# Input-load batching in the first table pass, and moving the third table's staging and bias to the Vector engine

A Trainium2 kernel in raw Bass, reviewed for correctness before it was run.

## The reference

~~~python
import numpy as np
import jax
import jax.numpy as jnp
def _softmax(x, axis=-1):
    return jax.nn.softmax(x, axis=axis)
def _gelu(x):
    return jax.nn.gelu(x, approximate=True)
def _silu(x):
    return jax.nn.silu(x)
def _sigmoid(x):
    return jax.nn.sigmoid(x)
def _layernorm(x, axis=-1, eps=1e-05):
    m = jnp.mean(x, axis=axis, keepdims=True)
    v = jnp.var(x, axis=axis, keepdims=True)
    return (x - m) / jnp.sqrt(v + eps)
def _scatter_add(tgt, idx, src, axis=0):
    return tgt.at[idx].add(src)
def _segment_sum(src, seg, n):
    return jax.ops.segment_sum(src, seg, n)
kernel_name = 'mk_gnn_resnorm_d2_gnn_r16_6e7d3a'
def setup_inputs(seed: int=0):
    np.random.seed(seed)
    _w = jnp.asarray
    def _rec_inputs():
        import jax
        import jax.numpy as jnp
        _gk = jax.random.key(seed)
        x = -0.0006008 + 1.001 * jax.random.normal(jax.random.fold_in(_gk, 1), (6250, 256), jnp.float32)
        src = jax.random.randint(jax.random.fold_in(_gk, 2), (100000,), 0, 6250, jnp.int32)
        dst = jnp.minimum((6250 * jax.random.uniform(jax.random.fold_in(_gk, 3), (100000,)) ** 2.0).astype(jnp.int32), 99999)
        _o = jnp.argsort(dst, stable=True)
        src = src[_o]
        dst = dst[_o]
        edge_attr_64 = -9.77346e-05 + 0.999888 * jax.random.normal(jax.random.fold_in(_gk, 12), (100000, 64), jnp.float32)
        return (x, src, dst, edge_attr_64)
    x, src, dst, edge_attr_64 = _rec_inputs()
    def _L0_gnn_setup():
        import jax, jax.numpy as jnp
        import numpy as np
        N_NODES = 625
        N_EDGES = 20000
        D = 256
        key = jax.random.key(seed)
        k1, k2, k3, k4, k5 = jax.random.split(key, 5)
        x = jax.random.normal(k1, (N_NODES, D), dtype=jnp.float32)
        src = jax.random.randint(k2, (N_EDGES,), 0, N_NODES, dtype=jnp.int32)
        dst = jax.random.randint(k3, (N_EDGES,), 0, N_NODES, dtype=jnp.int32)
        s = 1.0 / np.sqrt(D)
        theta_w = jax.random.uniform(k4, (D, D), jnp.float32, -s, s)
        theta_b = jnp.zeros((D,), jnp.float32)
        phi_w = jax.random.uniform(k5, (D, D), jnp.float32, -s, s)
        phi_b = jnp.zeros((D,), jnp.float32)
        return {'x': x, 'src': src, 'dst': dst, 'theta_w': theta_w, 'theta_b': theta_b, 'phi_w': phi_w, 'phi_b': phi_b}
    _L0_gnn_all = _L0_gnn_setup()
    _L0_gnn_in = {k: v for k, v in _L0_gnn_all.items() if k in ('theta_w', 'theta_b', 'phi_w', 'phi_b')}
    del _L0_gnn_all
    def _L1_gnn_setup():
        import jax, jax.numpy as jnp
        import numpy as np
        N_NODES = 3125
        N_EDGES = 50000
        FEAT = 256
        EDIM = 64
        OUT = 256
        key = jax.random.key(seed)
        ks = jax.random.split(key, 12)
        s_in = 1.0 / np.sqrt(FEAT)
        s_u = 1.0 / np.sqrt(OUT + EDIM)
        s_ro = 1.0 / np.sqrt(OUT)
        return {'x': jax.random.normal(ks[0], (N_NODES, FEAT), jnp.float32), 'he': jax.random.normal(ks[1], (N_EDGES, EDIM), jnp.float32), 'src': jax.random.randint(ks[2], (N_EDGES,), 0, N_NODES, jnp.int32), 'dst': jax.random.randint(ks[3], (N_EDGES,), 0, N_NODES, jnp.int32), 'W_in': jax.random.normal(ks[4], (FEAT, OUT), jnp.float32) * s_in, 'b_in': jnp.zeros((OUT,), jnp.float32), 'W_u0': jax.random.normal(ks[5], (OUT + EDIM, OUT), jnp.float32) * s_u, 'b_u0': jnp.zeros((OUT,), jnp.float32), 'W_u1': jax.random.normal(ks[6], (OUT + EDIM, OUT), jnp.float32) * s_u, 'b_u1': jnp.zeros((OUT,), jnp.float32), 'W_ro': jax.random.normal(ks[7], (OUT, OUT), jnp.float32) * s_ro, 'b_ro': jnp.zeros((OUT,), jnp.float32)}
    _L1_gnn_all = _L1_gnn_setup()
    _L1_gnn_in = {k: v for k, v in _L1_gnn_all.items() if k in ('W_in', 'b_in', 'W_u0', 'b_u0', 'W_u1', 'b_u1', 'W_ro', 'b_ro')}
    del _L1_gnn_all
    return {'x': x, 'src': src, 'dst': dst, 'edge_attr_64': edge_attr_64, 'L0_gnn_theta_w': _L0_gnn_in['theta_w'], 'L0_gnn_theta_b': _L0_gnn_in['theta_b'], 'L0_gnn_phi_w': _L0_gnn_in['phi_w'], 'L0_gnn_phi_b': _L0_gnn_in['phi_b'], 'L1_gnn_W_in': _L1_gnn_in['W_in'], 'L1_gnn_b_in': _L1_gnn_in['b_in'], 'L1_gnn_W_u0': _L1_gnn_in['W_u0'], 'L1_gnn_b_u0': _L1_gnn_in['b_u0'], 'L1_gnn_W_u1': _L1_gnn_in['W_u1'], 'L1_gnn_b_u1': _L1_gnn_in['b_u1'], 'L1_gnn_W_ro': _L1_gnn_in['W_ro'], 'L1_gnn_b_ro': _L1_gnn_in['b_ro']}
def reference(x, src, dst, edge_attr_64, L0_gnn_theta_w, L0_gnn_theta_b, L0_gnn_phi_w, L0_gnn_phi_b, L1_gnn_W_in, L1_gnn_b_in, L1_gnn_W_u0, L1_gnn_b_u0, L1_gnn_W_u1, L1_gnn_b_u1, L1_gnn_W_ro, L1_gnn_b_ro):
    import jax
    import jax.numpy as jnp
    def _L0_gnn_ref(x, src, dst, theta_w, theta_b, phi_w, phi_b):
        import jax, jax.numpy as jnp
        import numpy as np
        N_NODES = 625
        N_EDGES = 20000
        D = 256
        x_src = x[src]
        x_dst = x[dst]
        theta_x = (x_dst - x_src) @ theta_w.T + theta_b
        phi_x = x_src @ phi_w.T + phi_b
        e = jax.nn.relu(theta_x + phi_x)
        out = jax.ops.segment_max(e, dst, num_segments=x.shape[0])
        return jnp.where(jnp.isfinite(out), out, 0.0)
    def _L1_gnn_ref(x, he, src, dst, W_in, b_in, W_u0, b_u0, W_u1, b_u1, W_ro, b_ro):
        import jax, jax.numpy as jnp
        import numpy as np
        N_NODES = 3125
        N_EDGES = 50000
        FEAT = 256
        EDIM = 64
        OUT = 256
        n = x.shape[0]
        hv = x @ W_in + b_in
        deg = jax.ops.segment_sum(jnp.ones_like(dst, jnp.float32), dst, num_segments=n)
        has_in = (deg > 0)[:, None]
        for W, b in ((W_u0, b_u0), (W_u1, b_u1)):
            m = jnp.concatenate([hv[src], he], axis=-1)
            m = jax.nn.relu(m @ W + b)
            msg = jax.ops.segment_max(m, dst, num_segments=n)
            hv = jnp.where(has_in, msg + hv, hv)
        return jax.nn.relu(hv @ W_ro + b_ro)
    x = _layernorm(x + _L0_gnn_ref(x, src, dst, L0_gnn_theta_w, L0_gnn_theta_b, L0_gnn_phi_w, L0_gnn_phi_b), axis=-1)
    x = _layernorm(x + _L1_gnn_ref(x, edge_attr_64, src, dst, L1_gnn_W_in, L1_gnn_b_in, L1_gnn_W_u0, L1_gnn_b_u0, L1_gnn_W_u1, L1_gnn_b_u1, L1_gnn_W_ro, L1_gnn_b_ro), axis=-1)
    return x
_drawn_inputs = setup_inputs
def setup_inputs(seed=0):
    import zlib
    import numpy as np
    out = dict(_drawn_inputs(seed))
    spreads = {'L0_gnn_theta_b': (0.0, 0.1),
     'L0_gnn_phi_b': (0.0, 0.1),
     'L1_gnn_b_in': (0.0, 0.1),
     'L1_gnn_b_u0': (0.0, 0.1),
     'L1_gnn_b_u1': (0.0, 0.338),
     'L1_gnn_b_ro': (0.0, 0.315)}
    factors = {}
    for name, (base, spread) in spreads.items():
        noise = np.random.default_rng([zlib.crc32(name.encode()), seed]).standard_normal(out[name].shape)
        drawn = base * np.exp(spread * noise) if base else spread * noise
        out[name] = jnp.asarray(drawn.astype(out[name].dtype))
    for name, factor in factors.items():
        out[name] = (out[name] * factor).astype(out[name].dtype)
    return out
~~~

## The kernel before

This version passed the check below.

~~~python
import concourse.bass as bass
from concourse import mybir
from concourse.alu_op_type import AluOpType as ALU
from contextlib import ExitStack
P = 128
NODES, EDGES, D, ED = 6250, 100000, 256, 64
KH = D // P
BODY = 16
TURNS = -(-EDGES // (P * BODY))
STEPS = TURNS * BODY
SLOTS = P * STEPS
CH = 4
NCH = BODY // CH
PAIRS = BODY // 2
BANKS = 4
HALF = BODY // 2
TILES = -(-NODES // P)
GT = 7
GROUPS = TILES // GT
NPAD = TILES * P
ROUNDS = 3
EPS = 1e-5
LOWEST = -3.0e38
FAR = 1 << 20
NONE_LOW, NONE_ZERO, SPARE = SLOTS, SLOTS + 1, SLOTS + 2
QSTEPS = 12
NORM_STEPS = 3 * GT + 1
CONV, IN, NEXT0, NEXT1, OUT = range(5)
assert GROUPS * GT == TILES and TURNS == TILES
def gnn_kernel(nc, a):
    f32, bf16, i32 = mybir.dt.float32, mybir.dt.bfloat16, mybir.dt.int32
    ACT = mybir.ActivationFunctionType
    tables = [nc.dram_tensor(f"table{r}", [NPAD, D], f32, kind="Internal").ap() for r in range(ROUNDS)]
    runs = nc.dram_tensor("runs", [SPARE + P, D], f32, kind="Internal").ap()
    runs_by_part = runs[0:SLOTS, :].rearrange("(p t) f -> p t f", p=P)
    x1T = nc.dram_tensor("x1T", [P, TILES * D], f32, kind="Internal").ap()
    halves = lambda w: w.rearrange("(h k) o -> k h o", h=KH)
    ctx = ExitStack()
    with ctx:
        def sb(name, shape, dt=f32):
            return ctx.enter_context(nc.sbuf_tensor(name, shape, dt))
        def sem(name):
            return ctx.enter_context(nc.semaphore(name))
        x_sb = sb("x_sb", [P, TILES, D])
        hv_sb = sb("hv_sb", [P, TILES, D])
        gath = sb("gath", [P, BODY, D])
        hist = sb("hist", [P, BODY, D])
        he_sb = sb("he_sb", [P, NCH, CH // 2 * P])
        src_sb = sb("src_sb", [P, STEPS], i32)
        dst_i = sb("dst_i", [P, STEPS], i32)
        dst_f = sb("dst_f", [P, STEPS + 1])
        keep = sb("keep", [P, STEPS])
        lift = sb("lift", [P, STEPS])
        idx_ring = sb("idx_ring", [P, BODY], i32)
        end_low = sb("end_low", [P, TILES], i32)
        end_zero = sb("end_zero", [P, TILES], i32)
        fix_from = sb("fix_from", [P, 1], i32)
        fix_to = sb("fix_to", [P, 1], i32)
        fix_rows = sb("fix_rows", [P, D])
        fix_T = sb("fix_T", [P, KH, P])
        lastrow = sb("lastrow", [P, P])
        lastrow_i = sb("lastrow_i", [P, P], i32)
        joins = sb("joins", [P, P])
        joins_lift = sb("joins_lift", [P, P])
        w_theta = sb("w_theta", [P, KH, D])
        w_phi = sb("w_phi", [P, KH, D])
        w_diff = sb("w_diff", [P, KH, D])
        w_in = sb("w_in", [P, KH, D])
        w_inT = sb("w_inT", [P, KH, D])
        w_n0 = sb("w_n0", [P, KH, D])
        w_in_n0 = sb("w_in_n0", [P, KH, D])
        w_n1 = sb("w_n1", [P, KH, D])
        w_ro = sb("w_ro", [P, KH, D])
        w_e = [sb(f"w_e{r}", [P, 2 * D]) for r in range(2)]
        b_in_col = sb("b_in_col", [P, KH])
        b_in_cols = sb("b_in_cols", [P, KH, P])
        b_full = sb("b_full", [P, 5, D])
        b_add = sb("b_add", [P, D])
        b_parts = sb("b_parts", [P, 5, D], bf16)
        rest = sb("rest", [P, 5, D])
        part = [sb(f"part{n}", [P, 5, D], bf16) for n in range(3)]
        row_is = sb("row_is", [P, 3])
        ones_bf = sb("ones_bf", [P, P], bf16)
        none_rows = sb("none_rows", [1, 2 * D])
        ident = sb("ident", [P, P])
        col_no = sb("col_no", [P, P])
        part_no = sb("part_no", [P, 1])
        node_no = sb("node_no", [P, 1])
        bounds = sb("bounds", [P, 2])
        next_i = sb("next_i", [P, 2], i32)
        next_f = sb("next_f", [P, 2])
        onehot = sb("onehot", [P, P])
        above = sb("above", [P, P])
        junk = sb("junk", [P, STEPS])
        counts = sb("counts", [P, 3])
        found = sb("found", [P, 4])
        at_end = sb("at_end", [P, 4])
        back_T = sb("back_T", [P, D])
        stats = sb("stats", [P, GT, nc.vector.BN_STATS_DIM])
        mv = sb("mv", [P, GT, nc.vector.BN_AGGR_DIM])
        std = sb("std", [P, GT])
        rstd = sb("rstd", [P, GT])
        eps_col = sb("eps_col", [P, 1])
        work = [gath[:, k, :] for k in range(GT)]
        xT_ring = [gath[:, GT + k, :] for k in range(GT)]
        normal = [gath[:, GT + k, :] for k in range(GT)]
        turned = [hist[:, k, :] for k in range(GT)]
        staged = [hist[:, GT + k, :] for k in range(GT)]
        assert 2 * GT < BODY
        edge_ps = ctx.enter_context(nc.psum_tensor("edge_ps", [P, BANKS, 2 * D], f32))
        side_ps = ctx.enter_context(nc.psum_tensor("side_ps", [P, 4, 2 * D], f32))
        product_ps = [edge_ps[:, k // 2, (k % 2) * D:(k % 2 + 1) * D] for k in range(GT)]
        turned_ps = [side_ps[:, k // 2, (k % 2) * D:(k % 2 + 1) * D] for k in range(GT)]
        tile_pairs = [(k, min(k + 2, GT)) for k in range(0, GT, 2)]
        WRITES = 16 * len(tile_pairs)
        pair_end = [min(k - k % 2 + 2, GT) for k in range(GT)]
        query_ps = side_ps[:, 0:2, :].rearrange("p b f -> p (b f)")
        back_ps = side_ps[:, 2, 0:D]
        cleared = sem("cleared")
        conv_loaded = sem("conv_loaded")
        w_loaded = sem("w_loaded")
        x_loaded = sem("x_loaded")
        none_written = sem("none_written")
        consts_made = sem("consts_made")
        setup_step = sem("setup_step")
        weights_mult = sem("weights_mult")
        xT_landed = [sem(f"xT_landed{k}") for k in range(GT)]
        staged_written = sem("staged_written")
        waits_met = sem("waits_met")
        idx_ready = sem("idx_ready")
        gathered = [sem(f"gathered{q}") for q in range(PAIRS)]
        he_loaded = [sem(f"he_loaded{c}") for c in range(NCH)]
        pair_summed = sem("pair_summed")
        state_done = sem("state_done")
        stored = [sem(f"stored{c}") for c in range(NCH)]
        query = sem("query")
        dst_rows = sem("dst_rows")
        back_loaded = sem("back_loaded")
        back_product = sem("back_product")
        back_kept = sem("back_kept")
        fix_turned = sem("fix_turned")
        fix_scanned = sem("fix_scanned")
        fix_back = sem("fix_back")
        fix_read = sem("fix_read")
        fix_joined = sem("fix_joined")
        fix_written = sem("fix_written")
        row_landed = [sem(f"row_landed{k}") for k in range(GT)]
        norm_step = sem("norm_step")
        std_ready = sem("std_ready")
        normed = sem("normed")
        x1_kept = sem("x1_kept")
        tile_made = sem("tile_made")
        x1T_written = sem("x1T_written")
        tile_turned = sem("tile_turned")
        turned_out = sem("turned_out")
        product = sem("product")
        product_out = sem("product_out")
        conv_loads = [(w_theta[:, :, :], halves(a["theta_wT"])), (w_phi[:, :, :], halves(a["phi_wT"]))]
        weight_loads = [
            (src_sb[:, :], a["src"]), (dst_i[:, :], a["dst"]),
            (next_i[0:P - 1, 0:1], a["dst"][1:P, 0:1]), (next_i[0:P - 1, 1:2], a["dst"][1:P, STEPS - 1:STEPS]),
            (lastrow_i[:, :], a["dst_last"].partition_broadcast(P)),
            (w_inT[:, :, :], halves(a["W_inT"])), (w_n0[:, :, :], halves(a["W_u0"][0:D, :])),
            (b_in_col[:, :], a["b_in"].rearrange("(h k) -> k h", h=KH)),
            (rest[:, CONV, :], a["theta_b"].partition_broadcast(P)), (b_add[:, :], a["phi_b"].partition_broadcast(P)),
            (rest[:, NEXT0, :], a["b_u0"].partition_broadcast(P)),
            (b_full[:, IN, :], a["b_in"].partition_broadcast(P)),
            (b_full[:, NEXT1, :], a["b_u1"].partition_broadcast(P)),
            (b_full[:, OUT, :], a["b_ro"].partition_broadcast(P)),
            (w_in[:, :, :], halves(a["W_in"])), (w_n1[:, :, :], halves(a["W_u1"][0:D, :])),
            (w_ro[:, :, :], halves(a["W_ro"])),
        ] + [(w_e[r][ED * s:ED * (s + 1), D * s:D * (s + 1)], a[f"W_u{r}"][D:D + ED, :])
             for r in range(2) for s in range(2)]
        CLEARS = 3
        setup_at = {}
        def of_tile(t, g, k):
            return t[:, bass.ds(g * GT + k, 1), :].rearrange("p a f -> p (a f)")
        def of_group(t, g):
            return t[:, bass.ds(g * GT, GT), :]
        block = ctx.enter_context(nc.Block())
        @block.vector
        def _(dve):
            done = [0]
            V = nc.vector
            def after():
                dve.wait_ge(setup_step, done[0])
            def step(ins):
                ins.then_inc(setup_step, 1)
                done[0] += 1
            dve.sem_inc(state_done, 2 * BANKS)
            dve.sem_inc(query, 1)
            dve.sem_inc(back_kept, 1)
            V.memset(next_i[:, :], FAR).then_inc(cleared, 1)
            V.memset(w_e[0][:, :], 0.0).then_inc(cleared, 1)
            V.memset(w_e[1][:, :], 0.0).then_inc(cleared, 1)
            step(V.memset(none_rows[:, 0:D], LOWEST))
            step(V.memset(none_rows[:, D:], 0.0))
            setup_at["none rows"] = done[0]
            dve.wait_ge(conv_loaded, 16 * len(conv_loads))
            step(V.tensor_tensor(w_diff[:, :, :], w_phi[:, :, :], w_theta[:, :, :], ALU.subtract))
            setup_at["conv weights"] = done[0]
            step(V.memset(hist[:, BODY - 1, :], 0.0))
            step(V.memset(ones_bf[:, :], 1.0))
            step(V.memset(eps_col[:, :], EPS))
            dve.wait_ge(consts_made, 2)
            step(V.tensor_scalar(ident[:, :], col_no[:, :], part_no[:, 0:1], None, ALU.is_equal))
            for n in range(3):
                step(V.tensor_scalar(row_is[:, n:n + 1], part_no[:, :], float(n), None, ALU.is_equal))
            dve.wait_ge(w_loaded, 16 * len(weight_loads))
            for h in range(KH):
                step(V.tensor_copy(b_in_cols[:, h, :], b_in_col[:, h:h + 1].to_broadcast([P, P])))
            setup_at["b_in columns"] = done[0]
            step(V.tensor_copy(dst_f[:, 0:STEPS], dst_i[:, :]))
            step(V.tensor_scalar(dst_f[:, STEPS:], part_no[:, :], float(STEPS), None, ALU.mult))
            step(V.tensor_copy(next_f[:, :], next_i[:, :]))
            step(V.tensor_copy(lastrow[:, :], lastrow_i[:, :]))
            step(V.memset(keep[:, 0:1], 0.0))
            step(V.memset(joins[:, 0:1], 0.0))
            after()
            step(V.tensor_tensor(keep[:, 1:], dst_f[:, 1:STEPS], dst_f[:, 0:STEPS - 1], ALU.is_equal))
            step(V.tensor_tensor(joins[:, 1:], lastrow[:, 1:], lastrow[:, 0:P - 1], ALU.is_equal))
            step(V.tensor_copy(bounds[:, 0:1], dst_f[:, 0:1]))
            step(V.tensor_copy(bounds[:, 1:2], next_f[:, 0:1]))
            after()
            step(V.memset(bounds[0:1, 0:1], 0.0))
            step(V.tensor_scalar(lift[:, :], keep[:, :], 1.0, -LOWEST, ALU.subtract, ALU.mult))
            step(V.tensor_scalar(joins_lift[:, :], joins[:, :], 1.0, -LOWEST, ALU.subtract, ALU.mult))
            step(V.tensor_copy(node_no[:, :], part_no[:, :]))
            after()
            def pick_rows(q, along):
                dve.wait_ge(query, QSTEPS * q + 1)
                V.tensor_scalar(above[:, :], along, bounds[:, 0:1], None, ALU.is_ge).then_inc(query, 1)
                dve.wait_ge(query, QSTEPS * q + 2)
                V.scalar_tensor_tensor(onehot[:, :], along, bounds[:, 1:2], above[:, :], ALU.is_lt,
                                       ALU.mult).then_inc(query, 1)
            def find_ends(q, nodes, at_low, at_zero, by):
                dve.wait_ge(dst_rows, q + 1)
                n = [QSTEPS * q + 3]
                def then(ins):
                    ins.then_inc(query, 1)
                    n[0] += 1
                def earlier():
                    dve.wait_ge(query, n[0])
                then(V.tensor_scalar(junk[:, :], query_ps[:, 0:STEPS], nodes, 0.0, ALU.is_le, ALU.add,
                                     accum_out=counts[:, 0:1]))
                earlier()
                then(V.tensor_scalar(junk[:, :], query_ps[:, 0:STEPS], nodes, 0.0, ALU.is_lt, ALU.add,
                                     accum_out=counts[:, 1:2]))
                then(V.tensor_scalar(counts[:, 2:3], counts[:, 0:1], query_ps[:, STEPS:STEPS + 1], -1.0, ALU.add, ALU.add))
                earlier()
                then(V.tensor_tensor(found[:, 0:1], counts[:, 0:1], counts[:, 1:2], ALU.is_gt))
                for m, (none, at) in enumerate(((NONE_LOW, at_low), (NONE_ZERO, at_zero))):
                    then(V.tensor_scalar(found[:, 1 + m:2 + m], counts[:, 2:3], float(none), None, ALU.subtract))
                earlier()
                for m, (none, at) in enumerate(((NONE_LOW, at_low), (NONE_ZERO, at_zero))):
                    then(V.tensor_scalar(at, found[:, 1 + m:2 + m], found[:, 0:1], float(none), ALU.mult, ALU.add))
                then(V.tensor_scalar(bounds[:, :], bounds[:, :], by, None, ALU.subtract))
                then(V.tensor_scalar(node_no[:, :], node_no[:, :], by, None, ALU.add))
            pick_rows(0, lastrow[:, :])
            find_ends(0, dst_f[:, STEPS - 1:STEPS], at_end[:, 0:1], at_end[:, 1:2], 0.0)
            dve.wait_ge(query, QSTEPS + 1)
            step(V.tensor_copy(fix_from[:, :], at_end[:, 0:1]))
            step(V.tensor_tensor(at_end[:, 2:3], dst_f[:, STEPS - 1:STEPS], next_f[:, 1:2], ALU.not_equal))
            step(V.tensor_scalar(at_end[:, 3:4], part_no[:, :], float(SPARE), None, ALU.add))
            after()
            step(V.tensor_tensor(at_end[:, 0:1], at_end[:, 0:1], at_end[:, 3:4], ALU.subtract))
            after()
            step(V.scalar_tensor_tensor(fix_to[:, :], at_end[:, 0:1], at_end[:, 2:3], at_end[:, 3:4], ALU.mult, ALU.add))
            setup_at["rows to fix"] = done[0]
            dve.wait_ge(weights_mult, 1)
            step(V.tensor_copy(w_in_n0[:, :, :], side_ps[:, 2:4, 0:D]))
            step(V.tensor_tensor(b_full[:, NEXT0, :], side_ps[:, 2, D:], rest[:, NEXT0, :], ALU.add))
            step(V.tensor_tensor(b_full[:, CONV, :], rest[:, CONV, :], b_add[:, :], ALU.add))
            after()
            step(V.tensor_copy(part[0][:, :, :], b_full[:, :, :]))
            after()
            step(V.tensor_tensor(rest[:, :, :], b_full[:, :, :], part[0][:, :, :], ALU.subtract))
            after()
            step(V.tensor_copy(part[1][:, :, :], rest[:, :, :]))
            after()
            step(V.tensor_tensor(rest[:, :, :], rest[:, :, :], part[1][:, :, :], ALU.subtract))
            after()
            step(V.tensor_copy(part[2][:, :, :], rest[:, :, :]))
            step(V.tensor_scalar(b_parts[:, :, :], part[0][:, :, :], row_is[:, 0:1], None, ALU.mult))
            for m in (1, 2):
                after()
                step(V.scalar_tensor_tensor(b_parts[:, :, :], part[m][:, :, :], row_is[:, m:m + 1], b_parts[:, :, :],
                                            ALU.mult, ALU.add))
            setup_at["all"] = done[0]
            def edge_maxima(r, i):
                for j in range(BODY):
                    if r == 0 and j == HALF:
                        pick_rows(i + 1, col_no[:, :])
                    if j % CH == 0:
                        dve.wait_ge(stored[j // CH], (r * TURNS + i + 1) * 16)
                    if j % 2 == 0:
                        dve.wait_ge(pair_summed, (r * TURNS + i) * PAIRS + j // 2 + 1 + PAIRS)
                    dve.wait_ge(state_done, (r * TURNS + i) * BODY + j + 2 * BANKS)
                    fresh = lift if r == 0 else keep
                    V.scalar_tensor_tensor(hist[:, j, :], hist[:, (j - 1) % BODY, :], fresh[:, bass.ds(i * BODY + j, 1)],
                                           edge_ps[:, (j // 2) % BANKS, (j % 2) * D:(j % 2 + 1) * D],
                                           ALU.add if r == 0 else ALU.mult, ALU.max).then_inc(state_done, 1)
                if r == 0:
                    find_ends(i + 1, node_no[:, 0:1], end_low[:, bass.ds(i, 1)], end_zero[:, bass.ds(i, 1)], float(P))
                if r < 2:
                    dve.wait_ge(back_product, r * TILES + i + 2)
                    V.tensor_copy(hv_sb[:, bass.ds(i, 1), :].rearrange("p a f -> p (a f)"), back_ps).then_inc(back_kept, 1)
            def join_runs(r):
                dve.wait_ge(fix_turned, r + 1)
                for h in range(KH):
                    V.tensor_tensor_scan(fix_T[:, h, :], (joins_lift if r == 0 else joins)[:, :],
                                         side_ps[:, 0, h * P:(h + 1) * P], 0.0,
                                         ALU.add if r == 0 else ALU.mult, ALU.max).then_inc(fix_scanned, 1)
                dve.wait_ge(fix_back, r + 1)
                dve.wait_ge(fix_read, 16 * (r + 1))
                V.tensor_tensor(fix_rows[:, :], side_ps[:, 1, 0:D], fix_rows[:, :], ALU.max).then_inc(fix_joined, 1)
            def layer_norm(n, g, tiles, summed):
                base = NORM_STEPS * (n * GROUPS + g)
                def statistics(k):
                    dve.wait_ge(norm_step, base + max(2 * k, 1))
                    V.bn_stats(stats[:, k, :], tiles[k]).then_inc(norm_step, 1)
                for k in range(GT):
                    summed(k).then_inc(norm_step, 1)
                    if k > 0:
                        statistics(k - 1)
                statistics(GT - 1)
                dve.wait_ge(norm_step, base + 2 * GT)
                dve.sem_inc(waits_met, 1)
                for k in range(GT):
                    V.bn_aggr(mv[:, k, :], stats[:, k, :]).then_inc(norm_step, 1)
                dve.wait_ge(std_ready, n * GROUPS + g + 1)
                V.reciprocal(rstd[:, :], std[:, :]).then_inc(norm_step, 1)
                dve.wait_ge(norm_step, base + 3 * GT + 1)
                if n == 0:
                    dve.wait_ge(turned_out, (g + 1) * GT)
                    if not isinstance(g, int):
                        dve.wait_ge(x1_kept, g)
                else:
                    dve.wait_ge(staged_written, WRITES * (ROUNDS * GROUPS + g))
                for k in range(GT):
                    V.tensor_scalar(normal[k], tiles[k], mv[:, k, 0:1], rstd[:, k:k + 1], ALU.subtract,
                                    ALU.mult).then_inc(normed, 1)
            def conv_sums(g):
                if not isinstance(g, int):
                    dve.wait_ge(normed, g * GT)
                def summed(k):
                    dve.wait_ge(row_landed[k], 16 * (g + 1))
                    return V.scalar_tensor_tensor(work[k], of_tile(hv_sb, g, k), 0.0, of_tile(x_sb, g, k), ALU.max, ALU.add)
                layer_norm(0, g, work, summed)
            def out_sums(g):
                dve.wait_ge(normed, TILES + g * GT)
                dve.wait_ge(x1_kept, GROUPS)
                def summed(k):
                    dve.wait_ge(product, ROUNDS * TILES + g * GT + pair_end[k] + GT)
                    return V.scalar_tensor_tensor(staged[k], product_ps[k], 0.0, of_tile(x_sb, g, k), ALU.max, ALU.add)
                layer_norm(1, g, staged, summed)
            for r in range(ROUNDS):
                with dve.Fori(0, TURNS) as i:
                    edge_maxima(r, i)
                join_runs(r)
                if r == 0:
                    dve.wait_ge(x_loaded, 16 * TILES)
                    conv_sums(0)
                    with dve.Fori(1, GROUPS) as g:
                        conv_sums(g)
                if r == 2:
                    with dve.Fori(0, GROUPS) as g:
                        out_sums(g)
        @block.sync
        def _(sp):
            for c in range(NCH):
                sp.sem_inc(stored[c], 16)
            sp.sem_inc(x1T_written, 16)
            for to, of in conv_loads:
                sp.dma_start(to, of).then_inc(conv_loaded, 16)
            sp.wait_ge(cleared, CLEARS)
            for to, of in weight_loads:
                with nc.allow_non_contiguous_dma("small layouts"):
                    sp.dma_start(to, of).then_inc(w_loaded, 16)
            def write_table(r, g):
                for k, end in tile_pairs:
                    sp.wait_ge(product_out, (r * GROUPS + g) * GT + end + GT)
                    sp.dma_start(tables[r][bass.ds((g * GT + k) * P, (end - k) * P), :].rearrange("(k p) f -> p k f", p=P),
                                 hist[:, GT + k:GT + end, :]).then_inc(staged_written, 16)
            def store_runs(r, i):
                if r == 0:
                    sp.dma_start(x_sb[:, bass.ds(i, 1), :].rearrange("p a f -> p (a f)"),
                                 a["x"][bass.ds(i * P, P), :]).then_inc(x_loaded, 16)
                for c in range(NCH):
                    sp.wait_ge(state_done, (r * TURNS + i) * BODY + (c + 1) * CH + 2 * BANKS)
                    sp.dma_start(runs_by_part[:, bass.ds(i * BODY + c * CH, CH), :],
                                 hist[:, c * CH:(c + 1) * CH, :]).then_inc(stored[c], 16)
            def write_x1T(g):
                sp.wait_ge(turned_out, (g + 1) * GT + GT)
                sp.dma_start(x1T[:, bass.ds(g * GT * D, GT * D)],
                             hist[:, 0:GT, :].rearrange("p k f -> p (k f)")).then_inc(x1T_written, 16)
            with sp.Fori(0, GROUPS) as g:
                write_table(0, g)
            sp.wait_ge(setup_step, setup_at["none rows"])
            sp.dma_start(runs[NONE_LOW:NONE_ZERO + 1, :].rearrange("a f -> (a f)").unsqueeze(0),
                         none_rows[:, :]).then_inc(none_written, 16)
            with sp.Fori(0, TURNS) as i:
                store_runs(0, i)
            with sp.Fori(0, GROUPS) as g:
                write_x1T(g)
                write_table(1, g)
            with sp.Fori(0, TURNS) as i:
                store_runs(1, i)
            with sp.Fori(0, GROUPS) as g:
                write_table(2, g)
            with sp.Fori(0, TURNS) as i:
                store_runs(2, i)
            def write_out(g, k, end, rows):
                sp.wait_ge(normed, (GROUPS + g) * GT + end)
                sp.dma_start(a["out"][bass.ds((g * GT + k) * P, (end - k) * P), :].rearrange("(k p) f -> p k f", p=P)
                             if rows == P else a["out"][NODES - rows:NODES, :],
                             gath[:, GT + k:GT + end, :] if rows == P else normal[k][0:rows, :]).then_inc(staged_written, 16)
            with sp.Fori(0, GROUPS - 1) as g:
                for k, end in tile_pairs:
                    write_out(g, k, end, P)
            for k, end in tile_pairs:
                write_out(GROUPS - 1, k, end, P if end < GT else NODES - (TILES - 1) * P)
            sp.wait_ge(staged_written, WRITES * GROUPS * (ROUNDS + 1))
        @block.gpsimd
        def _(pool):
            nc.gpsimd.iota(col_no[:, :], [[1, P]], base=0, channel_multiplier=0,
                           allow_small_or_imprecise_dtypes=True).then_inc(consts_made, 1)
            nc.gpsimd.iota(part_no[:, :], [[0, 1]], base=0, channel_multiplier=1,
                           allow_small_or_imprecise_dtypes=True).then_inc(consts_made, 1)
            with pool.Fori(0, GROUPS) as g:
                for k in range(GT):
                    pool.wait_ge(product, g * GT + k + 1)
                    pool.dma_start(xT_ring[k], a["xT"][:, bass.ds((g * GT + k) * D, D)]).then_inc(xT_landed[k], 16)
            def gather_edges(r, i):
                for c in range(NCH):
                    if c % (NCH // 2) == 0:
                        pool.wait_ge(idx_ready, (r * TURNS + i) * 2 + c // (NCH // 2) + 1)
                    pool.wait_ge(pair_summed, (r * TURNS + i) * PAIRS + (c + 1) * CH // 2)
                    pool.sem_inc(waits_met, 1)
                    for j in range(c * CH, (c + 1) * CH):
                        pool.indirect_dma_start(gath[:, j, :], None, tables[r],
                                                bass.IndirectOffsetOnAxis(idx_ring[:, j:j + 1], 0)).then_inc(gathered[j // 2], 16)
            def join_partitions(r):
                for c in range(NCH):
                    pool.wait_ge(stored[c], 16 * (TURNS * (r + 1) + 1))
                if r == 0:
                    pool.wait_ge(setup_step, setup_at["rows to fix"])
                pool.indirect_dma_start(fix_rows[:, :], None, runs[0:SLOTS, :],
                                        bass.IndirectOffsetOnAxis(fix_from[:, 0:1], 0)).then_inc(fix_read, 16)
                pool.wait_ge(fix_joined, r + 1)
                pool.indirect_dma_start(runs, bass.IndirectOffsetOnAxis(fix_to[:, 0:1], 0), fix_rows[:, :],
                                        None).then_inc(fix_written, 16)
            def add_maxima(r):
                pool.wait_ge(fix_written, 16 * (r + 1))
                pool.wait_ge(back_kept, (r + 1) * TILES + 1 if r < 2 else 2 * TILES + 1)
                if r == 0:
                    pool.wait_ge(none_written, 16)
                    pool.wait_ge(query, QSTEPS * (TILES + 1) + 1)
                for t in range(TILES):
                    if t >= GT:
                        pool.wait_ge(row_landed[t % GT], 16 * (r * GROUPS + t // GT))
                    rows = (end_low if r == 0 else end_zero)[:, t:t + 1]
                    pool.indirect_dma_start(hv_sb[:, t, :], None, runs[0:SPARE, :], bass.IndirectOffsetOnAxis(rows, 0),
                                            compute_op=ALU.add).then_inc(row_landed[t % GT], 16)
            for r in range(ROUNDS):
                pool.wait_ge(staged_written, WRITES * GROUPS * (r + 1))
                if r == 1:
                    pool.wait_ge(x1_kept, GROUPS)
                with pool.Fori(0, TURNS) as i:
                    gather_edges(r, i)
                join_partitions(r)
                add_maxima(r)
        @block.scalar
        def _(act):
            act.sem_inc(turned_out, GT)
            act.sem_inc(product_out, GT)
            def stage(r, g):
                for k, end in tile_pairs:
                    act.wait_ge(product, r * TILES + g * GT + end + GT)
                    if k == 0 and not (r == 0 and isinstance(g, int)):
                        act.wait_ge(staged_written, WRITES * (r * GROUPS + g))
                    nc.scalar.copy(hist[:, GT + k:GT + end, :].rearrange("p k f -> p (k f)"),
                                   edge_ps[:, k // 2, 0:(end - k) * D]).then_inc(product_out, end - k)
            def feed_edges(r, i):
                for c in range(NCH):
                    act.wait_ge(pair_summed, (r * TURNS + i) * PAIRS + (c + 1) * CH // 2)
                    if r > 0:
                        act.dma_start(he_sb[:, c, :], a["he"][:, bass.ds((i * NCH + c) * (CH // 2) * P, CH // 2 * P)]
                                      ).then_inc(he_loaded[c], 16)
                    if c % 2 == 1:
                        j = (c - 1) * CH
                        nc.scalar.copy(idx_ring[:, j:j + 2 * CH], src_sb[:, bass.ds(i * BODY + j, 2 * CH)]
                                       ).then_inc(idx_ready, 1)
                if r < 2:
                    act.wait_ge(back_product, r * TILES + i + 1)
                    act.dma_start(back_T[:, :], (a["xT"] if r == 0 else x1T)[:, bass.ds(i * D, D)]).then_inc(back_loaded, 16)
            def copy_tile(r, g, k):
                act.wait_ge(row_landed[k], 16 * (r * GROUPS + g + 1))
                nc.scalar.copy(work[k], of_tile(hv_sb, g, k)).then_inc(tile_made, 1)
            def turn_out(r, g, copy_next=False):
                for k, end in tile_pairs:
                    act.wait_ge(tile_turned, r * TILES + g * GT + end)
                    act.wait_ge(product, (r + 1) * TILES + g * GT + end)
                    if r == 0 and k == 0:
                        act.wait_ge(x1T_written, 16 * (g + 1))
                    nc.scalar.copy(hist[:, k:end, :].rearrange("p k f -> p (k f)"),
                                   side_ps[:, k // 2, 0:(end - k) * D]).then_inc(turned_out, end - k)
                    if copy_next:
                        for t in range(k, end):
                            copy_tile(r, g + 1, t)
            def keep_normed(g):
                act.wait_ge(normed, (g + 1) * GT)
                nc.scalar.copy(of_group(x_sb, g).rearrange("p k f -> p (k f)"),
                               gath[:, GT:2 * GT, :].rearrange("p k f -> p (k f)")).then_inc(x1_kept, 1)
            def deviations(n, g):
                act.wait_ge(norm_step, NORM_STEPS * (n * GROUPS + g) + 3 * GT)
                nc.scalar.activation(std[:, :], mv[:, :, 1:2].rearrange("p k o -> p (k o)"), ACT.Sqrt,
                                     bias=eps_col[:, 0:1]).then_inc(std_ready, 1)
            stage(0, 0)
            with act.Fori(1, GROUPS) as g:
                stage(0, g)
            act.wait_ge(w_loaded, 16 * len(weight_loads))
            with act.Fori(0, TURNS) as i:
                feed_edges(0, i)
            deviations(0, 0)
            turn_out(0, 0)
            keep_normed(0)
            with act.Fori(1, GROUPS) as g:
                deviations(0, g)
                stage(1, g - 1)
                turn_out(0, g)
                keep_normed(g)
            stage(1, GROUPS - 1)
            act.wait_ge(x1T_written, 16 * (GROUPS + 1))
            with act.Fori(0, TURNS) as i:
                feed_edges(1, i)
            for k in range(GT):
                copy_tile(1, 0, k)
            with act.Fori(0, GROUPS - 1) as g:
                turn_out(1, g, copy_next=True)
                stage(2, g)
            turn_out(1, GROUPS - 1)
            stage(2, GROUPS - 1)
            with act.Fori(0, TURNS) as i:
                feed_edges(2, i)
            for k in range(GT):
                copy_tile(2, 0, k)
            turn_out(2, 0, copy_next=True)
            with act.Fori(0, GROUPS - 2) as g:
                turn_out(2, g + 1, copy_next=True)
                deviations(1, g)
            turn_out(2, GROUPS - 1)
            deviations(1, GROUPS - 2)
            deviations(1, GROUPS - 1)
        @block.tensor
        def _(pe):
            T = nc.tensor
            pe.sem_inc(pair_summed, PAIRS)
            pe.sem_inc(product, GT)
            pe.sem_inc(back_product, 1)
            def linear(to, left, right, bias=None):
                for h in range(KH):
                    last = T.matmul(to, left[:, h * P:(h + 1) * P], right[:, h, :], start=(h == 0),
                                    stop=(bias is None and h == KH - 1))
                if bias is not None:
                    last = T.matmul(to, ones_bf[:, :], b_parts[:, bias, :], start=False, stop=True)
                return last
            def pick(q):
                pe.wait_ge(query, QSTEPS * q + 3)
                for lo, hi in ((0, 2 * D), (2 * D, STEPS + 1)):
                    last = T.matmul(query_ps[:, lo:hi], onehot[:, :], dst_f[:, lo:hi], start=True, stop=True)
                last.then_inc(dst_rows, 1)
            def first_tables(g):
                for k in range(GT):
                    pe.wait_ge(xT_landed[k], 16 * g + 16)
                    pe.wait_ge(product_out, g * GT + pair_end[k])
                    linear(product_ps[k], xT_ring[k], w_diff).then_inc(product, 1)
            pe.wait_ge(setup_step, setup_at["conv weights"])
            with pe.Fori(0, GROUPS) as g:
                first_tables(g)
            pick(0)
            pe.wait_ge(setup_step, setup_at["b_in columns"])
            for m in range(KH):
                for h in range(KH):
                    T.matmul(side_ps[:, 2 + m, 0:D], w_inT[:, h, m * P:(m + 1) * P], w_n0[:, h, :], start=(h == 0),
                             stop=(h == KH - 1))
            for h in range(KH):
                last = T.matmul(side_ps[:, 2, D:], b_in_cols[:, h, :], w_n0[:, h, :], start=(h == 0), stop=(h == KH - 1))
            last.then_inc(weights_mult, 1)
            def messages(r, i):
                for c in range(NCH):
                    if r > 0:
                        pe.wait_ge(he_loaded[c], 16 * ((r - 1) * TURNS + i + 1))
                    for q in range(c * CH // 2, (c + 1) * CH // 2):
                        pe.wait_ge(state_done, ((r * TURNS + i) * PAIRS + q + 1) * 2)
                        bank = edge_ps[:, q % BANKS, :]
                        if r > 0:
                            at = (q % (CH // 2)) * P
                            T.matmul(bank, he_sb[:, c, at:at + P], w_e[r - 1][:, :], start=True, stop=False)
                        pe.wait_ge(gathered[q], 2 * 16 * (r * TURNS + i + 1))
                        T.matmul(bank, ident[:, :], gath[:, 2 * q:2 * q + 2, :].rearrange("p s f -> p (s f)"),
                                 start=(r == 0), stop=True).then_inc(pair_summed, 1)
                    if c == 1 and r < 2:
                        if r == 0:
                            pe.wait_ge(setup_step, setup_at["all"])
                        pe.wait_ge(back_loaded, 16 * (r * TILES + i + 1))
                        pe.wait_ge(back_kept, r * TILES + i + 1)
                        linear(back_ps, back_T, w_theta if r == 0 else w_in,
                               CONV if r == 0 else IN).then_inc(back_product, 1)
                if r == 0:
                    pick(i + 1)
            def turn(r, g, tiles=range(GT)):
                for k in tiles:
                    if r == 0:
                        pe.wait_ge(normed, g * GT + k + 1)
                    else:
                        pe.wait_ge(tile_made, (r - 1) * TILES + g * GT + k + 1)
                    pe.wait_ge(turned_out, r * TILES + g * GT + pair_end[k])
                    tile = (normal if r == 0 else work)[k]
                    for h in range(KH):
                        last = T.transpose(turned_ps[k][:, h * P:(h + 1) * P], tile[:, h * P:(h + 1) * P], ident[:, :])
                    last.then_inc(tile_turned, 1)
            def multiply(r, g, tiles=range(GT)):
                for k in tiles:
                    pe.wait_ge(turned_out, r * TILES + g * GT + k + 1 + GT)
                    if r < 2:
                        pe.wait_ge(product_out, (r + 1) * TILES + g * GT + pair_end[k])
                    else:
                        pe.wait_ge(norm_step, NORM_STEPS * (GROUPS + g - 1) + 2 * pair_end[k] - 2)
                    linear(product_ps[k], turned[k], (w_in_n0, w_n1, w_ro)[r],
                           (NEXT0, NEXT1, OUT)[r]).then_inc(product, 1)
            for r in range(ROUNDS):
                pe.wait_ge(product_out, (r + 1) * TILES + GT)
                with pe.Fori(0, TURNS) as i:
                    messages(r, i)
                pe.wait_ge(state_done, (r + 1) * STEPS + 2 * BANKS)
                if r == 0:
                    pe.wait_ge(query, QSTEPS * (TILES + 1) + 1)
                for h in range(KH):
                    last = T.transpose(side_ps[:, 0, h * P:(h + 1) * P], hist[:, BODY - 1, h * P:(h + 1) * P], ident[:, :])
                last.then_inc(fix_turned, 1)
                pe.wait_ge(fix_scanned, KH * (r + 1))
                for h in range(KH):
                    last = T.transpose(side_ps[:, 1, h * P:(h + 1) * P], fix_T[:, h, :], ident[:, :])
                last.then_inc(fix_back, 1)
                pe.wait_ge(fix_joined, r + 1)
                if r < 2:
                    with pe.Fori(0, GROUPS) as g:
                        turn(r, g)
                        multiply(r, g)
                else:
                    turn(2, 0)
                    with pe.Fori(0, GROUPS - 1) as g:
                        for k, end in tile_pairs:
                            turn(2, g + 1, range(k, end))
                            multiply(2, g, range(k, end))
                    multiply(2, GROUPS - 1)
def kernel(x, src, dst, edge_attr_64, L0_gnn_theta_w, L0_gnn_theta_b, L0_gnn_phi_w, L0_gnn_phi_b, L1_gnn_W_in,
           L1_gnn_b_in, L1_gnn_W_u0, L1_gnn_b_u0, L1_gnn_W_u1, L1_gnn_b_u1, L1_gnn_W_ro, L1_gnn_b_ro):
    import numpy as np
    import concourse.bacc as bacc
    from concourse.bass_utils import run_bass_kernel_spmd
    def pad(v, n, fill=0):
        v = np.asarray(v)
        return np.concatenate([v, np.full((n - v.shape[0],) + v.shape[1:], fill, v.dtype)])
    x_pad = pad(x, NPAD)
    dst_pad = pad(dst, SLOTS, NPAD).reshape(P, STEPS)
    he = pad(edge_attr_64, SLOTS).reshape(P, STEPS // 2, 2, ED)
    arrays = {
        "x": x_pad,
        "xT": x_pad.reshape(TILES, P, KH, P).transpose(3, 0, 2, 1).reshape(P, TILES * D),
        "src": pad(src, SLOTS).reshape(P, STEPS),
        "dst": dst_pad,
        "dst_last": dst_pad[:, STEPS - 1],
        "he": he.transpose(2, 3, 1, 0).reshape(P, STEPS // 2 * P),
        "theta_wT": np.asarray(L0_gnn_theta_w).T, "theta_b": L0_gnn_theta_b,
        "phi_wT": np.asarray(L0_gnn_phi_w).T, "phi_b": L0_gnn_phi_b,
        "W_in": L1_gnn_W_in, "W_inT": np.asarray(L1_gnn_W_in).T, "b_in": L1_gnn_b_in,
        "W_u0": L1_gnn_W_u0, "b_u0": L1_gnn_b_u0, "W_u1": L1_gnn_W_u1, "b_u1": L1_gnn_b_u1,
        "W_ro": L1_gnn_W_ro, "b_ro": L1_gnn_b_ro,
    }
    nc = bacc.Bacc("TRN2", target_bir_lowering=False, num_devices=1)
    given, aps = {}, {}
    for name, v in arrays.items():
        v = np.ascontiguousarray(v)
        given[f"in_{name}"] = v
        aps[name] = nc.dram_tensor(f"in_{name}", v.shape, mybir.dt.from_np(v.dtype), kind="ExternalInput").ap()
    aps["out"] = nc.dram_tensor("out_nodes", [NODES, D], mybir.dt.float32, kind="ExternalOutput").ap()
    gnn_kernel(nc, aps)
    return run_bass_kernel_spmd(nc, [given], core_ids=[0]).results[0]["out_nodes"]
~~~

## The change

The first table pass loads the transposed node tiles in pairs instead of one at a time, so there are fewer and larger DMAs and one semaphore per pair. The third table (`tables[2]`) no longer adds its bias with an extra matmul on TensorE. VectorE adds `b_full[:, NEXT1, :]` while it moves the product from PSUM to `hist`, which also takes that staging off ScalarE during the dense phase after round 1.

~~~diff
--- before.py
+++ after.py
@@ -123,9 +123,9 @@
         none_written = sem("none_written")
         consts_made = sem("consts_made")
         setup_step = sem("setup_step")
         weights_mult = sem("weights_mult")
-        xT_landed = [sem(f"xT_landed{k}") for k in range(GT)]
+        xT_landed = [sem(f"xT_landed{k}") for k in range(len(tile_pairs))]
         staged_written = sem("staged_written")
         waits_met = sem("waits_met")
         idx_ready = sem("idx_ready")
         gathered = [sem(f"gathered{q}") for q in range(PAIRS)]
@@ -346,8 +346,16 @@
                 def summed(k):
                     dve.wait_ge(row_landed[k], 16 * (g + 1))
                     return V.scalar_tensor_tensor(work[k], of_tile(hv_sb, g, k), 0.0, of_tile(x_sb, g, k), ALU.max, ALU.add)
                 layer_norm(0, g, work, summed)
+            def stage_with_bias(g):
+                for k, end in tile_pairs:
+                    dve.wait_ge(product, 2 * TILES + g * GT + end + GT)
+                    if k == 0:
+                        dve.wait_ge(staged_written, WRITES * (2 * GROUPS + g))
+                    for t in range(k, end):
+                        last = V.tensor_tensor(staged[t], product_ps[t], b_full[:, NEXT1, :], ALU.add)
+                    last.then_inc(product_out, end - k)
             def out_sums(g):
                 dve.wait_ge(normed, TILES + g * GT)
                 dve.wait_ge(x1_kept, GROUPS)
                 def summed(k):
@@ -362,8 +370,11 @@
                     dve.wait_ge(x_loaded, 16 * TILES)
                     conv_sums(0)
                     with dve.Fori(1, GROUPS) as g:
                         conv_sums(g)
+                if r == 1:
+                    with dve.Fori(0, GROUPS) as g:
+                        stage_with_bias(g)
                 if r == 2:
                     with dve.Fori(0, GROUPS) as g:
                         out_sums(g)
         @block.sync
@@ -427,11 +438,12 @@
                            allow_small_or_imprecise_dtypes=True).then_inc(consts_made, 1)
             nc.gpsimd.iota(part_no[:, :], [[0, 1]], base=0, channel_multiplier=1,
                            allow_small_or_imprecise_dtypes=True).then_inc(consts_made, 1)
             with pool.Fori(0, GROUPS) as g:
-                for k in range(GT):
-                    pool.wait_ge(product, g * GT + k + 1)
-                    pool.dma_start(xT_ring[k], a["xT"][:, bass.ds((g * GT + k) * D, D)]).then_inc(xT_landed[k], 16)
+                for k, end in tile_pairs:
+                    pool.wait_ge(product, g * GT + end)
+                    pool.dma_start(gath[:, GT + k:GT + end, :].rearrange("p k f -> p (k f)"),
+                                   a["xT"][:, bass.ds((g * GT + k) * D, (end - k) * D)]).then_inc(xT_landed[k // 2], 16)
             def gather_edges(r, i):
                 for c in range(NCH):
                     if c % (NCH // 2) == 0:
                         pool.wait_ge(idx_ready, (r * TURNS + i) * 2 + c // (NCH // 2) + 1)
@@ -537,11 +549,9 @@
             for k in range(GT):
                 copy_tile(1, 0, k)
             with act.Fori(0, GROUPS - 1) as g:
                 turn_out(1, g, copy_next=True)
-                stage(2, g)
             turn_out(1, GROUPS - 1)
-            stage(2, GROUPS - 1)
             with act.Fori(0, TURNS) as i:
                 feed_edges(2, i)
             for k in range(GT):
                 copy_tile(2, 0, k)
@@ -571,9 +581,9 @@
                     last = T.matmul(query_ps[:, lo:hi], onehot[:, :], dst_f[:, lo:hi], start=True, stop=True)
                 last.then_inc(dst_rows, 1)
             def first_tables(g):
                 for k in range(GT):
-                    pe.wait_ge(xT_landed[k], 16 * g + 16)
+                    pe.wait_ge(xT_landed[k // 2], 16 * g + 16)
                     pe.wait_ge(product_out, g * GT + pair_end[k])
                     linear(product_ps[k], xT_ring[k], w_diff).then_inc(product, 1)
             pe.wait_ge(setup_step, setup_at["conv weights"])
             with pe.Fori(0, GROUPS) as g:
@@ -627,9 +637,9 @@
                         pe.wait_ge(product_out, (r + 1) * TILES + g * GT + pair_end[k])
                     else:
                         pe.wait_ge(norm_step, NORM_STEPS * (GROUPS + g - 1) + 2 * pair_end[k] - 2)
                     linear(product_ps[k], turned[k], (w_in_n0, w_n1, w_ro)[r],
-                           (NEXT0, NEXT1, OUT)[r]).then_inc(product, 1)
+                           (NEXT0, None, OUT)[r]).then_inc(product, 1)
             for r in range(ROUNDS):
                 pe.wait_ge(product_out, (r + 1) * TILES + GT)
                 with pe.Fori(0, TURNS) as i:
                     messages(r, i)
~~~

## The check

The check is the build for the chip, then a run in the instruction-level simulator with its race detector on. The run must end, and the outputs must be finite and agree with the reference within bounds. The ways it can end:

A. it passes
B. a data race: two accesses to the same memory (SBUF, PSUM or DRAM) that nothing orders, a PSUM bank conflict among them
C. a semaphore race: a wait that different increments can meet, or an increment or clear that is not ordered with a wait and can change what the wait sees
D. deadlock or hang: instructions wait on each other for ever, whether the build finds the cycle, the simulator stops, or the run times out
E. NaN or inf turns up in an output or on the way
F. wrong values: finite, but they differ from the reference by more than the check allows
G. a read of memory that was never written or still holds another tile's data, or an access out of bounds
H. the build refuses the kernel: no space, an operand or instruction that the hardware rules do not allow, or a check of the builder such as low-precision accumulation
I. the chip stops the program with an error

## The review, before the run

Constants: `GT` = 7, `GROUPS` = 7, `TILES` = 49, `tile_pairs` = (0,2),(2,4),(4,6),(6,7), `WRITES` = 64.

**Paired xT loads.**
- `product` starts at 7. For g = 0, `pool.wait_ge(product, g * GT + end)` asks at most 7, so it passes at once.
- For g = 1, pair 0 asks 9, which means both tiles of that pair in group 0 are multiplied. The slots are free.
- PE reaches those products only after `xT_landed[k // 2]` hit 16(g+1), so two loads never share a semaphore in flight.
- `gath[:, GT + k:GT + end, :]` flattened matches `xT_ring` and the tile-major columns of `xT`. The last access ends at 48·256+256 = 12544, which is exactly `TILES * D`.

**`product` waits in `stage_with_bias`.** `2 * TILES + g * GT + end + GT` is the threshold that ScalarE's `stage(2, g)` used. Both tiles of a PSUM bank are complete before VectorE reads it.

**`product_out`, now raised by two engines.**
- ScalarE's part ends at 7+98 = 105.
- PE waits for 105 before round 1's messages, and VectorE's first increment needs a product made after that. All ScalarE increments therefore precede all VectorE ones.
- SP's waits for table 1 are finished too, because VectorE first waits for `staged_written` ≥ 64·14.
- The total is 7+147 = 154, which is what PE wants at round 2 (3·49+7). SP's last wait for table 2 is also 154.

**PSUM banks.**
- PE rewrites pair 0 for g+1 after `product_out` ≥ 98+7(g+1)+2, which is VectorE's increment for pair 0 of group g.
- That increment covers both tiles of a pair, so PE and VectorE do not meet in a bank.
- ScalarE reads only `side_ps` in this phase.

**One increment per pair (least trusted).** `last.then_inc(product_out, end - k)` sits only on the second `tensor_tensor`.
- The first one's write to `staged[k]` and its PSUM read rely on VectorE completing in order. The Trainium skill's PSUM page calls this queue strict FIFO and says engine-attached updates fire on completion.
- PE already depends on the same pattern in `linear` and `pick`.
- A single wait that covers the next two VectorE operations also has precedent, in `find_ends`.

**`hist` reuse.**
- Before group 0, VectorE has passed `fix_read` in `join_runs(1)`. Pool issued that gather only after every `stored[c]`, so round 1's stores have left slots 7–13.
- Between groups, the `k == 0` wait on `staged_written` covers all four table DMAs of the previous group.
- Slot 15, the carried state, is not touched.
- Round 2's scan writes `hist` only after `pair_summed`. That follows the gathers, which follow `staged_written` ≥ 64·21.

**ScalarE without `stage(2, …)`.**
- `turn_out(1, g)` keeps its own waits on `tile_turned` and `product`.
- ScalarE may enter `feed_edges(2, 0)` earlier, but `he_sb` and `idx_ring` are guarded by `pair_summed`, and the dense phase uses neither.

**Deadlock.** VectorE waits on PE's products. These need ScalarE's `turn_out`, Pool's `row_landed` and VectorE's previous group. `add_maxima(1)` needs `fix_joined` and `back_kept`, both raised before `stage_with_bias`. No cycle is found.

**Values and operands.**
- `b_full[:, NEXT1, :]` is `b_u1` broadcast over partitions. It is loaded under `w_loaded`, which VectorE awaited, and never overwritten.
- PE passes `None` only for round 1, and `linear` then sets `stop` on the second half. The bias is added once, in fp32, in place of three bf16 parts.
- Each `tensor_tensor` has one PSUM and one SBUF input, both from partition 0, and an fp32 SBUF output.

Chances: A 0.84, B 0.06, C 0.03, D 0.02, E 0.005, F 0.02, G 0.01, H 0.01, I 0.005.

Forecast: A

## The result

The version passed the check.

## Which parts matter

Each of these was run through the same check:

- the change without its part at lines 431 to 433 (from `for k in range(GT):`) of the kernel before: was refused by the build ("IndexError: list index out of range /   line 698, in kernel: gnn_kernel(nc, aps) /   line 435, in gnn_kernel: @block.gpsimd")
- the change without its part at lines 575 to 631 (from `pe.wait_ge(xT_landed[k], 16 * g + 16)`) of the kernel before: was refused by the build ("IndexError: list index out of range /   line 699, in kernel: gnn_kernel(nc, aps) /   line 565, in gnn_kernel: @block.tensor")

## Why

The change passed. Three things had to hold: every wait on a moved or merged increment still counts the right number, every reused slot is still released before it is rewritten, and the bias is added once.

**Paired loads into `gath`.** One DMA now fills up to two slots, so it must wait until PE has read each of them. `pool.wait_ge(product, g * GT + end)` does this. `product` starts at 7, so for g = 1 the first pair waits for 9, which is both tiles of that pair in group 0. A wait left at `k + 1` would let the load overwrite the second slot while PE may still read it, a data race (not run).

**The semaphore list.** `xT_landed` shrank to four entries, so Pool and PE must both index by `k // 2`. The two runs with a part left out show that the old index `k` no longer fits the list. With the old Pool loop or the old PE part the build stops with "IndexError: list index out of range". Each semaphore gains 16 per group, and PE waits for `16 * g + 16`. The next load on it follows products that PE made after that wait, so two loads never share it in flight.

**`product_out` with two producers.** ScalarE's increments end at 7 + 49 + 49 = 105. PE asks for 105 before round 1's messages, and VectorE's first increment needs a product made later (`product` ≥ 107). No wait can therefore be met by VectorE's increments while a ScalarE one is still outstanding. VectorE adds 7 × 7 = 49 and reaches 154. PE's wait before round 2 and SP's last wait for table 2 both ask for 154. An increment of 1 per pair would have left SP short at group 0's third pair (111 wanted, 109 reached). VectorE would then wait for `staged_written` for ever (not run).

**PSUM banks.** VectorE reads a bank only after `2 * TILES + g * GT + end + GT`, when its tiles of that group are complete. PE rewrites the first pair for g = 1 at `product_out` ≥ 107, which is VectorE's increment for that pair of group 0.

**`hist` slots 7 to 13.** Before group 0, VectorE has passed `fix_read` in `join_runs(1)`. Pool issued that gather only after every `stored[c]` reached its count for rounds 0 and 1. Between groups, `dve.wait_ge(staged_written, WRITES * (2 * GROUPS + g))` covers all four table DMAs. After the loop, round 2's scan waits on `pair_summed`. Those sums need gathers that Pool starts only at `staged_written` ≥ 1344.

**Bias.** PE passes `None` for round 1 and `linear` then sets `stop` on the second half. VectorE adds the fp32 `b_full[:, NEXT1, :]` once. Leaving `NEXT1` in PE as well would have added it twice (not run).

**What the evidence does not settle.** Both partial runs stop while the kernel is being built, so they say nothing about the staging half. That half rests on the full pass and the counts above. No run shown isolates the single increment that covers two `tensor_tensor` operations, and no timing is shown.

## On a chip

The pass does not measure whether, on silicon, the first `tensor_tensor` of a pair has landed in `hist` when the second one's increment fires. The Trainium skill's PSUM page supports it (VectorE's queue is strict FIFO and engine-attached updates fire on completion). Its VectorE page reports stale same-engine reads between consecutive operations without a semaphore, and neither page measures this exact case, a DMA that reads the bytes or a PE write that reuses the bank.

## The review in hindsight

The forecast was right. The deciding step was the treatment of `product_out` as a semaphore with two producers: "All ScalarE increments therefore precede all VectorE ones", backed by 105 and then 154. With the `fix_read` and `staged_written` arguments for `hist`, it covered the counts and the buffer reuse that this move put at risk.

It also named the least certain line, `last.then_inc(product_out, end - k)`. The support there was partly weak: "PE already depends on the same pattern in `linear` and `pick`" is about another engine, and the `find_ends` precedent is about waits, not increments. Every earlier VectorE instruction in this kernel carries its own increment, so the change brings a pattern new to that engine. Of the reasons given, the strict-FIFO argument is the one that bears on this line, and no run isolates it.

## What to carry to other kernels

When work moves from one engine to another, recount every semaphore it raised, and show that no wait can be met by one engine's increments while one of the other's that it counts is still outstanding. Then check that the new engine is ordered behind each earlier reader of the buffers it now writes, by its own wait or through a chain of waits. When several loads are merged into one, the slot-free wait must cover every tile that the merged load overwrites, and every index into a shortened semaphore list must change with it; here the build refused the change with either the Pool part or the PE part left out.
